# Down projection of the mixture-of-experts FFN moved to one plain fp32 matmul per pair, with its own weight loads and a new weight-split schedule

A Trainium2 kernel in raw Bass, reviewed for correctness before it was run.

## The reference

~~~python
import numpy as np
import jax
import jax.numpy as jnp
def _softmax(x, axis=-1):
    return jax.nn.softmax(x, axis=axis)
def _gelu(x):
    return jax.nn.gelu(x, approximate=True)
def _silu(x):
    return jax.nn.silu(x)
def _sigmoid(x):
    return jax.nn.sigmoid(x)
def _layernorm(x, axis=-1, eps=1e-05):
    m = jnp.mean(x, axis=axis, keepdims=True)
    v = jnp.var(x, axis=axis, keepdims=True)
    return (x - m) / jnp.sqrt(v + eps)
def _scatter_add(tgt, idx, src, axis=0):
    return tgt.at[idx].add(src)
def _segment_sum(src, seg, n):
    return jax.ops.segment_sum(src, seg, n)
kernel_name = 'mk_macaron_d1_jaxref_r8_cac156'
def setup_inputs(seed: int=0):
    np.random.seed(seed)
    _w = jnp.asarray
    def _L0_attn_setup():
        import jax, jax.numpy as jnp
        import numpy as np
        B, M, D, H, K, V = (4, 256, 128, 16, 64, 64)
        key = jax.random.key(seed)
        ks = jax.random.split(key, 5)
        return {'x': jax.random.normal(ks[0], (B, M, D), dtype=jnp.float32), 'P_q': jax.random.normal(ks[1], (H, D, K), dtype=jnp.float32) * 0.02, 'P_k': jax.random.normal(ks[2], (H, D, K), dtype=jnp.float32) * 0.02, 'P_v': jax.random.normal(ks[3], (H, D, V), dtype=jnp.float32) * 0.02, 'P_o': jax.random.normal(ks[4], (H, D, V), dtype=jnp.float32) * 0.02}
    _L0_attn_in = _L0_attn_setup()
    def _L0_ffn_setup():
        import jax, jax.numpy as jnp
        import numpy as np
        B, S, H = (2, 256, 128)
        E, F, K = (64, 64, 8)
        G, TG = (8, 4)
        SCALE = 2.5
        F_SH = 64
        def _gate(x, gate_w, gate_bias):
            scores = jax.nn.sigmoid(x @ gate_w.T)
            sc = scores + gate_bias[None, :]
            T = x.shape[0]
            group_scores = jax.lax.top_k(sc.reshape(T, G, E // G), 2)[0].sum(-1)
            _, gidx = jax.lax.top_k(group_scores, TG)
            gmask = jnp.zeros((T, G), sc.dtype).at[jnp.arange(T)[:, None], gidx].set(1.0)
            smask = jnp.repeat(gmask, E // G, axis=1)
            masked = jnp.where(smask > 0, sc, -jnp.inf)
            _, tidx = jax.lax.top_k(masked, K)
            tw = jnp.take_along_axis(scores, tidx, axis=1)
            tw = tw / (tw.sum(-1, keepdims=True) + 1e-20)
            return (tidx, tw * SCALE)
        key = jax.random.key(seed)
        ks = jax.random.split(key, 9)
        def w(k, shape, fan_in):
            return jax.random.normal(k, shape, jnp.float32) / np.float32(np.sqrt(fan_in))
        return {'hidden_states': jax.random.normal(ks[0], (B, S, H), jnp.float32), 'gate_w': w(ks[1], (E, H), H), 'gate_bias': jax.random.normal(ks[2], (E,), jnp.float32) * 0.01, 'We_gate': w(ks[3], (E, H, F), H), 'We_up': w(ks[4], (E, H, F), H), 'We_down': w(ks[5], (E, F, H), F), 'Ws_gate': w(ks[6], (H, F_SH), H), 'Ws_up': w(ks[7], (H, F_SH), H), 'Ws_down': w(ks[8], (F_SH, H), F_SH)}
    _L0_ffn_in = _L0_ffn_setup()
    _d = {'L0_attn_x': _L0_attn_in['x'], 'L0_attn_P_q': _L0_attn_in['P_q'], 'L0_attn_P_k': _L0_attn_in['P_k'], 'L0_attn_P_v': _L0_attn_in['P_v'], 'L0_attn_P_o': _L0_attn_in['P_o'], 'L0_ffn_gate_w': _L0_ffn_in['gate_w'], 'L0_ffn_gate_bias': _L0_ffn_in['gate_bias'], 'L0_ffn_We_gate': _L0_ffn_in['We_gate'], 'L0_ffn_We_up': _L0_ffn_in['We_up'], 'L0_ffn_We_down': _L0_ffn_in['We_down'], 'L0_ffn_Ws_gate': _L0_ffn_in['Ws_gate'], 'L0_ffn_Ws_up': _L0_ffn_in['Ws_up'], 'L0_ffn_Ws_down': _L0_ffn_in['Ws_down']}
    _x0 = _d['L0_attn_x']
    _d['L0_attn_x'] = jax.random.normal(jax.random.fold_in(jax.random.key(seed), 1), (16, 256, 128), dtype=_x0.dtype)
    del _x0
    return _d
def reference(L0_attn_x, L0_attn_P_q, L0_attn_P_k, L0_attn_P_v, L0_attn_P_o, L0_ffn_gate_w, L0_ffn_gate_bias, L0_ffn_We_gate, L0_ffn_We_up, L0_ffn_We_down, L0_ffn_Ws_gate, L0_ffn_Ws_up, L0_ffn_Ws_down):
    def _L0_attn_ref(x, P_q, P_k, P_v, P_o):
        import jax, jax.numpy as jnp
        import numpy as np
        B, M, D, H, K, V = (4, 256, 128, 16, 64, 64)
        Q = jnp.einsum('bmd,hdk->bhmk', x, P_q)
        Kt = jnp.einsum('bmd,hdk->bhmk', x, P_k)
        Vt = jnp.einsum('bmd,hdv->bhmv', x, P_v)
        scale = 1.0 / jnp.sqrt(jnp.asarray(K, dtype=x.dtype))
        logits = jnp.einsum('bhmk,bhnk->bhmn', Q, Kt) * scale
        m = logits.shape[-1]
        causal = jnp.tril(jnp.ones((m, m), dtype=bool))
        logits = jnp.where(causal[None, None], logits, jnp.asarray(-jnp.inf, dtype=logits.dtype))
        weights = jax.nn.softmax(logits, axis=-1)
        o = jnp.einsum('bhmn,bhnv->bhmv', weights, Vt)
        y = jnp.einsum('bhmv,hdv->bmd', o, P_o)
        return y
    def _L0_ffn_ref(hidden_states, gate_w, gate_bias, We_gate, We_up, We_down, Ws_gate, Ws_up, Ws_down):
        import jax, jax.numpy as jnp
        import numpy as np
        B, S, H = (2, 256, 128)
        E, F, K = (64, 64, 8)
        G, TG = (8, 4)
        SCALE = 2.5
        F_SH = 64
        def _gate(x, gate_w, gate_bias):
            scores = jax.nn.sigmoid(x @ gate_w.T)
            sc = scores + gate_bias[None, :]
            T = x.shape[0]
            group_scores = jax.lax.top_k(sc.reshape(T, G, E // G), 2)[0].sum(-1)
            _, gidx = jax.lax.top_k(group_scores, TG)
            gmask = jnp.zeros((T, G), sc.dtype).at[jnp.arange(T)[:, None], gidx].set(1.0)
            smask = jnp.repeat(gmask, E // G, axis=1)
            masked = jnp.where(smask > 0, sc, -jnp.inf)
            _, tidx = jax.lax.top_k(masked, K)
            tw = jnp.take_along_axis(scores, tidx, axis=1)
            tw = tw / (tw.sum(-1, keepdims=True) + 1e-20)
            return (tidx, tw * SCALE)
        b, s, h = hidden_states.shape
        x = hidden_states.reshape(-1, h).astype(jnp.float32)
        tidx, tw = _gate(x, gate_w, gate_bias)
        T = x.shape[0]
        w_dense = jnp.zeros((T, E), tw.dtype).at[jnp.arange(T)[:, None], tidx].add(tw)
        def body(acc, ws):
            wg, wu, wdn, cw = ws
            hmid = jax.nn.silu(x @ wg) * (x @ wu)
            return (acc + cw[:, None] * (hmid @ wdn), None)
        y, _ = jax.lax.scan(body, jnp.zeros_like(x), (We_gate, We_up, We_down, w_dense.T))
        y = y.reshape(b, s, h)
        shared = jax.nn.silu(hidden_states @ Ws_gate) * (hidden_states @ Ws_up) @ Ws_down
        return y + shared
    x = L0_attn_x
    x = x + 0.5 * _L0_ffn_ref(_layernorm(x, axis=-1), L0_ffn_gate_w, L0_ffn_gate_bias, L0_ffn_We_gate, L0_ffn_We_up, L0_ffn_We_down, L0_ffn_Ws_gate, L0_ffn_Ws_up, L0_ffn_Ws_down)
    x = x + _L0_attn_ref(_layernorm(x, axis=-1), L0_attn_P_q, L0_attn_P_k, L0_attn_P_v, L0_attn_P_o)
    x = x + 0.5 * _L0_ffn_ref(_layernorm(x, axis=-1), L0_ffn_gate_w, L0_ffn_gate_bias, L0_ffn_We_gate, L0_ffn_We_up, L0_ffn_We_down, L0_ffn_Ws_gate, L0_ffn_Ws_up, L0_ffn_Ws_down)
    return x
_drawn_inputs = setup_inputs
def setup_inputs(seed=0):
    import zlib
    import numpy as np
    out = dict(_drawn_inputs(seed))
    spreads = {}
    factors = {'L0_attn_P_q': 6.67, 'L0_attn_P_k': 8.0}
    for name, (base, spread) in spreads.items():
        noise = np.random.default_rng([zlib.crc32(name.encode()), seed]).standard_normal(out[name].shape)
        drawn = base * np.exp(spread * noise) if base else spread * noise
        out[name] = jnp.asarray(drawn.astype(out[name].dtype))
    for name, factor in factors.items():
        out[name] = (out[name] * factor).astype(out[name].dtype)
    return out
~~~

## The kernel before

This version passed the check below.

Parts that the change does not touch are left out, as marked.

~~~python
from contextlib import ExitStack
import concourse.bass as bass
from concourse import mybir
F32 = mybir.dt.float32
F32R = mybir.dt.float32r
BF16 = mybir.dt.bfloat16
ALU = mybir.AluOpType
ACT = mybir.ActivationFunctionType
AX_X = mybir.AxisListType.X
P = 128
D = 128
E = 64
F = 64
NG = 8
TOPK_GROUPS = 4
PAIRS = E // 2
SLOTS = PAIRS + 1
H = 16
HD = 64
SEQ = 256
CT = 4
CHUNK = CT * P
SCALE = 2.5
LN_EPS = 1e-5
OFF = -3.0e38
TAKEN = -3.3e38
MASKED = -1.0e30
LN_STEPS = 3
ROUTE_STEPS = 25
LEAD_F = 6
GROUP = 8
SPREAD = 4
PIECES_AFTER = {1: (6, 7, 8), 2: (9, 10, 11), 3: (12, 13, 14), 5: (15, 16, 17)}
LANDINGS = 6
SPLITS = {3: (3,), 4: (4,), 5: (5,), 8: (6,), 10: (7,), 11: (8,), 12: (9,), 13: (10,), 14: (11,),
          28: (12, 13, 14), 30: (15,), 31: (16,), 32: (17,)}
LEAD_A = 3
def weight_pieces(w, dr):
    pieces = []
    n = GROUP * P
    def add(hi, lo, src):
        rows, cols = hi.shape
        pieces.append((w["landing"][0:rows, len(pieces) % LANDINGS, 0:cols], hi, lo, src))
    for j in range(PAIRS // GROUP):
        c = slice(j * n, (j + 1) * n)
        experts = slice(2 * j * GROUP, 2 * (j + 1) * GROUP)
        for kind in ("wg", "wu"):
            add(w[kind + "_hi"][:, c], w[kind + "_lo"][:, c], dr[kind][experts].rearrange("e d f -> d e f"))
        add(w["wd_hi"][:, c], w["wd_lo"][:, c], dr["wd"][experts].rearrange("(n t) f h -> (t f) n h", t=2))
    c = slice(PAIRS * P, PAIRS * P + F)
    for i, (kind, src) in enumerate((("wg", "sg"), ("wu", "su"))):
        pieces.append((w["landing"][:, 0, i * F:(i + 1) * F], w[kind + "_hi"][:, c], w[kind + "_lo"][:, c], dr[src]))
    c = slice(PAIRS * P, PAIRS * P + D)
    pieces.append((w["landing"][0:F, 0, 2 * F:2 * F + D], w["wd_hi"][0:F, c], w["wd_lo"][0:F, c], dr["sd"]))
    for i, kind in enumerate(("pq", "pk", "pv")):
        pieces.append((w["landing"][:, 2 * i + 1, :], w[kind + "_hi"][:, :], w[kind + "_lo"][:, :],
                       dr[kind].rearrange("h d k -> d h k")))
    return pieces
class Parts:
    pass
def router_buffers(ctx, nc):
    def sb(name, shape, dt=F32):
        return ctx.enter_context(nc.sbuf_tensor("r_" + name, shape, dt))
    xn = sb("xn", [P, CT, D])
    stats = sb("stats", [P, CT, 6])
    moments = sb("moments", [P, CT, 2])
    veps = sb("veps", [P, CT])
    rstd = sb("rstd", [P, CT])
    hold = sb("hold", [P, 1])
    xT_hi = sb("xT_hi", [P, 2 * CHUNK], F32R)
    xT_lo = sb("xT_lo", [P, 2 * CHUNK], F32R)
    mixT = sb("mixT", [P, CHUNK // 2])
    yT = sb("yT", [P, CHUNK])
    score = sb("score", [P, CT * E])
    biased = sb("biased", [P, CT * E])
# ... lines 76 to 94 left out
def router(ctx, nc, tag, w, x_all, mix_rows, b):
    def sem(name):
        return ctx.enter_context(nc.semaphore(tag + name))
# ... lines 98 to 127 left out
    def on_scalar(act, misc):
        def xT_high(n):
            act.wait_ge(xn_turned, n + 1)
            nc.scalar.copy(xT_hi[:, half(n, CHUNK)], misc[:, :]).then_inc(xT_hi_done, 1)
        def sigmoid(n):
            act.wait_ge(logits_done, 2 * n + 1)
# ... lines 134 to 140 left out
        def copy_mixT(n):
            act.wait_ge(mix_turned, n + 1)
            if not (isinstance(n, int) and n == 0):
                act.wait_ge(mix_stored, 32 * n)
            nc.scalar.copy(mixT[:, :], misc[:, 0:CHUNK // 2]).then_inc(mixT_done, 1)
        return xT_high, sigmoid, copy_score, copy_mixT
    def on_vector(dve, misc):
# ... lines 148 to 175 left out
        def xT_low(n):
            dve.wait_ge(xT_hi_done, n + 1)
            nc.vector.tensor_tensor(xT_lo[:, half(n, CHUNK)], misc[:, :],
                                    xT_hi[:, half(n, CHUNK)].bitcast(F32), ALU.subtract).then_inc(xT_lo_done, 1)
        def route(n, i):
            tt, V = nc.vector.tensor_tensor, nc.vector
# ... lines 182 to 259 left out
        return ln_moments, ln_apply, xT_low, route
    def on_gpsimd(pool):
        veps, moments, rstd = b.veps, b.moments, b.rstd
        def rstd_of(n):
            pool.wait_ge(ln_step, LN_STEPS * n + 2)
            nc.gpsimd.tensor_tensor(veps[:, :], moments[:, :, 1], w["eps"][:, 0:veps.shape[1]], ALU.add)\
                .then_inc(rstd_step, 1)
            pool.wait_ge(rstd_step, 2 * n + 1)
            if not (isinstance(n, int) and n == 0):
                pool.wait_ge(ln_step, LN_STEPS * n)
            nc.gpsimd.tensor_tensor(rstd[:, :], veps[:, :], w["minus_half"][:, :], ALU.pow).then_inc(rstd_step, 1)
        return rstd_of
    def on_sync(sp):
        def store_mix(n):
            sp.wait_ge(mixT_done, n + 1)
            row = mix_rows[n] if isinstance(n, int) else mix_rows[bass.ds(n, 1)].rearrange("a e t -> (a e) t")
            row = row.rearrange("e (j h t) -> e h j t", h=2, t=P)
# ... lines 277 to 287 left out
def tiles(c):
    return slice(c * CT, (c + 1) * CT) if isinstance(c, int) else bass.ds(c * CT, CT)
def half(c, width):
    o = (c % 2) * width
    return slice(o, o + width) if isinstance(c, int) else bass.ds(o, width)
def ffn(nc, tag, w, x_all, psum, mix_rows, b, route_by, rows=None, load=None, out=None):
    NC = x_all.shape[1] // CT
    gate_bank, up_bank = psum[0:3], psum[3:6]
    acc, misc = psum[6], psum[7]
    with ExitStack() as ctx:
        def sb(name, shape, dt=F32):
            return ctx.enter_context(nc.sbuf_tensor(tag + name, shape, dt))
        def sem(name):
            return ctx.enter_context(nc.semaphore(tag + name))
        mix_wide = sb("mix_wide", [P, 2, SPREAD, CHUNK])
        hid = sb("hid", [P, 3, CHUNK])
        hid_hi = sb("hid_hi", [P, 3, CHUNK], F32R)
        hid_lo = sb("hid_lo", [P, 3, CHUNK], F32R)
        gate_done, up_done, down_done = sem("gate_done"), sem("up_done"), sem("down_done")
        silu_done, gated, weighted = sem("silu_done"), sem("gated"), sem("weighted")
        hid_hi_done, hid_lo_done = sem("hid_hi_done"), sem("hid_lo_done")
        yT_done, y_turned, x_updated = sem("yT_done"), sem("y_turned"), sem("x_updated")
        mix_spread = [sem("mix_spread0"), sem("mix_spread1")]
        first_spread = sem("first_spread")
        stored = sem("stored")
        if load:
            x, dr = load
            pieces = weight_pieces(w, dr)
            gw_raw = sb("gw_raw", [E, D])
            attn_piece, shared_piece = len(pieces) - 3, len(pieces) - 6
            landed = [sem(f"landed{n}") for n in range(len(pieces))]
            x_first, x_rest, gw_landed, bias_landed, po_landed = (
                sem(n) for n in ("x_first", "x_rest", "gw_landed", "bias_landed", "po_landed"))
            hi_split, lo_split, gw_turned, gw_split = sem("hi_split"), sem("lo_split"), sem("gw_turned"), sem("gw_split")
            po_turned, po_copied = sem("po_turned"), sem("po_copied")
            const_step, ident_ready, earlier_ready, padded, wd_padded = (
                sem(n) for n in ("const_step", "ident_ready", "earlier_ready", "padded", "wd_padded"))
        GROUPS = PAIRS // SPREAD
        xT_hi, xT_lo, yT = b.xT_hi, b.xT_lo, b.yT
        xT_lo_done, score_done, mixT_done, mix_stored = (
            route_by.xT_lo_done, route_by.score_done, route_by.mixT_done, route_by.mix_stored)
        MOMENTS, APPLY, TURN_XN, LOGITS, TURN_LOGITS, ROUTE_FROM, TURN_MIX = 6, 7, 9, 11, 13, 14, 27
        TURN_PO = (20, 22)
        def place(c, q):
            return (c, q) if q < SLOTS else (c + 1, q - SLOTS)
        def splits(c, q):
            return SPLITS.get(q, ()) if load and isinstance(c, int) and c == 0 else ()
        def body(engine_slot, c, last):
            for q in range(LEAD_F, SLOTS + LEAD_F):
                if not last or q < SLOTS + 5:
                    engine_slot(c, q, last)
        def run(engine, engine_slot):
# ... lines 340 to 348 left out
        def _(pe):
            turn_xn, logits, turn_logits, turn_mix = route_by.on_tensor(pe, misc)
            turn_row = rows.on_tensor(pe, misc) if rows else None
            def turn_gw():
                pe.wait_ge(ident_ready, 1)
                pe.wait_ge(gw_landed, 16)
                nc.tensor.transpose(acc[:, 0:E], gw_raw[:, :], w["ident"][0:E, 0:E]).then_inc(gw_turned, 1)
            def turn_po(i):
                if i == 0:
                    pe.wait_ge(po_landed, 16)
                    pe.wait_ge(score_done, 4)
                else:
                    pe.wait_ge(po_copied, i)
                for j in range(4):
                    mm = nc.tensor.transpose(misc[:, j * P:(j + 1) * P], w["po"][:, (4 * i + j) * P:(4 * i + j + 1) * P],
                                             w["ident"][:, :])
                mm.then_inc(po_turned, 1)
            def three(bank, kind, p, rhs_hi, rhs_lo, start=True, stop=True):
                hi, lo = w[kind + "_hi"][:, p * P:(p + 1) * P], w[kind + "_lo"][:, p * P:(p + 1) * P]
                nc.tensor.matmul(bank[:, :], hi, rhs_hi, start=start, stop=False)
                nc.tensor.matmul(bank[:, :], lo, rhs_hi, start=False, stop=False)
                return nc.tensor.matmul(bank[:, :], hi, rhs_lo, start=False, stop=stop)
            def up(c, p):
                first = isinstance(c, int) and c == 0
                xh, xl = xT_hi[:, half(c, CHUNK)], xT_lo[:, half(c, CHUNK)]
                if p == 0:
                    pe.wait_ge(xT_lo_done, c + 1)
                g, u = gate_bank[p % 3], up_bank[p % 3]
                if p >= 3 or not first:
                    pe.wait_ge(silu_done, SLOTS * c + p - 2)
                if load and first and p % GROUP == 0:
                    pe.wait_ge(lo_split, 3 * (p // GROUP) + 1)
                    if p == PAIRS:
                        pe.wait_ge(padded, 2)
                three(g, "wg", p, xh, xl).then_inc(gate_done, 1)
                if p >= 3 or not first:
                    pe.wait_ge(gated, SLOTS * c + p - 2)
                if load and first and p % GROUP == 0:
                    pe.wait_ge(lo_split, 3 * (p // GROUP) + 2)
                three(u, "wu", p, xh, xl).then_inc(up_done, 1)
            def down(c, p):
                pe.wait_ge(hid_lo_done, SLOTS * c + p + 1)
                if p == 0 and not (isinstance(c, int) and c == 0):
                    pe.wait_ge(yT_done, c)
                if load and isinstance(c, int) and c == 0 and p % GROUP == 0:
                    pe.wait_ge(lo_split, 3 * (p // GROUP) + 3)
                    if p == PAIRS:
                        pe.wait_ge(wd_padded, 2)
                three(acc, "wd", p, hid_hi[:, p % 3, :], hid_lo[:, p % 3, :],
                      start=(p == 0), stop=(p == PAIRS)).then_inc(down_done, 1)
            def turn_y(c, last):
                pe.wait_ge(yT_done, c + 1)
                pe.wait_ge(mixT_done, c + 1 if last else c + 2)
                for j in range(CT):
                    mm = nc.tensor.transpose(misc[:, j * P:(j + 1) * P], yT[:, j * P:(j + 1) * P], w["ident"][:, :])
                mm.then_inc(y_turned, 1)
            def slot(c, q, last):
                if q < SLOTS or not last:
                    up(*place(c, q))
                if 3 <= q < SLOTS + 3 or (q >= SLOTS + 3 and not last):
                    down(*place(c, q - 3))
                if not last and q >= LEAD_F:
                    if q == TURN_XN:
# ... lines 412 to 422 left out
                if rows and last and q == TURN_XN:
                    pe.wait_ge(rows.ln_step, LN_STEPS)
                    turn_row()
                if q == SLOTS + 4:
                    if rows and last:
                        pe.wait_ge(rows.xT_lo_done, 1)
# ... lines 429 to 438 left out
            if load:
                turn_mix(0)
            run(pe, slot)
        @block.scalar
        def _(act):
            xT_high, sigmoid, copy_score, copy_mixT = route_by.on_scalar(act, misc)
            row_high = rows.on_scalar(act, misc) if rows else None
            def weight_high(n):
                act.wait_ge(landed[n], 16)
                raw, hi, _, _ = pieces[n]
                nc.scalar.copy(hi, raw).then_inc(hi_split, 1)
            def copy_po(i):
                act.wait_ge(po_turned, i + 1)
                nc.scalar.copy(w["po"][:, 4 * i * P:4 * (i + 1) * P], misc[:, :]).then_inc(po_copied, 1)
            def silu(c, p):
                act.wait_ge(gate_done, SLOTS * c + p + 1)
                if p >= 3 or not (isinstance(c, int) and c == 0):
                    act.wait_ge(hid_lo_done, SLOTS * c + p - 2)
                nc.scalar.activation(hid[:, p % 3, :], gate_bank[p % 3][:, :], ACT.Silu).then_inc(silu_done, 1)
            def high(c, p):
                if p == PAIRS:
                    act.wait_ge(gated, SLOTS * (c + 1))
                else:
                    act.wait_ge(weighted, PAIRS * c + p + 1)
                if p >= 3 or not (isinstance(c, int) and c == 0):
                    act.wait_ge(down_done, SLOTS * c + p - 2)
                nc.scalar.copy(hid_hi[:, p % 3, :], hid[:, p % 3, :]).then_inc(hid_hi_done, 1)
            def copy_y(c):
                act.wait_ge(down_done, SLOTS * (c + 1))
                nc.scalar.mul(yT[:, :], acc[:, :], 0.5).then_inc(yT_done, 1)
            def slot(c, q, last):
                if q == SLOTS + 3:
                    copy_y(c)
                if q < SLOTS or not last:
                    silu(*place(c, q))
                if 1 <= q < SLOTS + 1 or (q >= SLOTS + 1 and not last):
                    high(*place(c, q - 1))
                if not last and q >= LEAD_F:
                    if q == TURN_XN:
                        xT_high(c + 1)
                    if q == LOGITS:
                        sigmoid(c + 1)
                    if q == TURN_LOGITS:
                        copy_score(c + 1)
                    if load and isinstance(c, int) and c == 0 and q in TURN_PO:
                        copy_po(TURN_PO.index(q))
# ... lines 485 to 488 left out
                for n in splits(c, q):
                    weight_high(n)
            if load:
                act.wait_ge(gw_turned, 1)
                nc.scalar.copy(w["gw_hi"][:, 0:E], acc[:, 0:E]).then_inc(gw_split, 1)
                xT_high(0)
                weight_high(0)
                weight_high(1)
                sigmoid(0)
                copy_score(0)
                weight_high(2)
            for p in range(3):
                silu(0, p)
            if load:
                copy_mixT(0)
            high(0, 0)
            high(0, 1)
            run(act, slot)
        @block.vector
        def _(dve):
            ln_moments, ln_apply, xT_low, route = route_by.on_vector(dve, misc)
            row_moments, row_apply, row_low = rows.on_vector(dve, misc) if rows else (None, None, None)
            def weight_low(n):
                dve.wait_ge(hi_split, n + 1)
                raw, hi, lo, _ = pieces[n]
                nc.vector.tensor_tensor(lo, raw, hi.bitcast(F32), ALU.subtract).then_inc(lo_split, 1)
            def gated_product(c, p):
                dve.wait_ge(silu_done, SLOTS * c + p + 1)
                dve.wait_ge(up_done, SLOTS * c + p + 1)
                nc.vector.tensor_tensor(hid[:, p % 3, :], up_bank[p % 3][:, :], hid[:, p % 3, :], ALU.mult)\
                    .then_inc(gated, 1)
            def weighted_product(c, p):
                dve.wait_ge(gated, SLOTS * c + p + 1)
                g = p // SPREAD
                first = isinstance(c, int) and c == 0
                if first and p == 0:
                    dve.wait_ge(first_spread, 32)
                elif p % SPREAD == 0 or (first and p == 1):
                    dve.wait_ge(mix_spread[g % 2], 32 * (c * (GROUPS // 2) + g // 2 + 1))
                nc.vector.tensor_tensor(hid[:, p % 3, :], mix_wide[:, g % 2, p % SPREAD, :], hid[:, p % 3, :],
                                        ALU.mult).then_inc(weighted, 1)
            def update_x(c):
                dve.wait_ge(y_turned, c + 1)
                t = x_all[:, tiles(c), :].rearrange("p t d -> p (t d)")
                nc.vector.tensor_tensor(t, misc[:, :], t, ALU.add).then_inc(x_updated, 1)
            def slot(c, q, last):
                routing = not last and ROUTE_FROM <= q <= ROUTE_FROM + ROUTE_STEPS // 2
                if q < SLOTS or not last:
                    n, p = place(c, q)
                    gated_product(n, p)
                    if routing:
                        route(c + 1, 2 * (q - ROUTE_FROM))
                    if p < PAIRS:
                        weighted_product(n, p)
                    if routing:
                        route(c + 1, 2 * (q - ROUTE_FROM) + 1)
                if not last and q >= LEAD_F:
# ... lines 546 to 551 left out
                    if q == TURN_XN:
                        xT_low(c + 1)
                if q == SLOTS + 4:
                    update_x(c)
                if rows and last:
                    if q == MOMENTS:
                        row_moments(0)
                    if q == APPLY:
                        row_apply(0)
                    if q == TURN_XN:
                        row_low(0, 0)
                for n in splits(c, q):
                    weight_low(n)
            if load:
                for kind in ("wd_hi", "wd_lo"):
                    nc.vector.memset(w[kind][F:P, PAIRS * P:SLOTS * P].bitcast(F32), 0.0).then_inc(wd_padded, 1)
                dve.wait_ge(x_first, 16)
                ln_moments(0)
                ln_apply(0)
                dve.wait_ge(gw_split, 1)
                nc.vector.tensor_tensor(w["gw_lo"][:, 0:E], acc[:, 0:E], w["gw_hi"][:, 0:E].bitcast(F32),
                                        ALU.subtract).then_inc(gw_split, 1)
                xT_low(0)
                weight_low(0)
                weight_low(1)
                dve.wait_ge(bias_landed, 16)
                for i in range(ROUTE_STEPS):
                    if i == 9:
                        dve.wait_ge(earlier_ready, 1)
                    route(0, i)
                weight_low(2)
            for p in range(3):
                gated_product(0, p)
            for p in range(3):
                weighted_product(0, p)
            run(dve, slot)
        @block.gpsimd
        def _(pool):
            rstd_of = route_by.on_gpsimd(pool)
            def first_constants():
                nc.gpsimd.memset(w["ident"][:, :], 0.0).then_inc(const_step, 1)
                pool.wait_ge(const_step, 1)
                nc.gpsimd.affine_select(out=w["ident"][:, :], in_=w["ident"][:, :], compare_op=ALU.not_equal,
                                        fill=1.0, base=0, pattern=[[-1, P]], channel_multiplier=1)\
                    .then_inc(ident_ready, 1)
                nc.gpsimd.memset(w["minus_half"][:, :], -0.5).then_inc(const_step, 1)
                nc.gpsimd.memset(w["eps"][:, :], LN_EPS).then_inc(const_step, 1)
                nc.gpsimd.memset(w["gw_hi"][:, E:P].bitcast(F32), 0.0).then_inc(const_step, 1)
                nc.gpsimd.memset(w["gw_lo"][:, E:P].bitcast(F32), 0.0).then_inc(padded, 1)
                pool.wait_ge(const_step, 3)
            def other_constants():
                earlier = w["earlier"][:, :].rearrange("p (g h) -> p g h", g=NG)
                nc.gpsimd.memset(w["earlier"][:, :], 1.0).then_inc(const_step, 1)
                pool.wait_ge(const_step, 5)
                nc.gpsimd.affine_select(out=earlier, in_=earlier, compare_op=ALU.is_gt, fill=0.0, base=0,
                                        pattern=[[1, NG], [-1, NG]], channel_multiplier=0).then_inc(earlier_ready, 1)
                for kind in ("wg_hi", "wg_lo", "wu_hi", "wu_lo"):
                    m = nc.gpsimd.memset(w[kind][:, PAIRS * P + F:SLOTS * P].bitcast(F32), 0.0)
                m.then_inc(padded, 1)
                nc.gpsimd.memset(w["mask"][:, :], 0.0).then_inc(const_step, 1)
                nc.gpsimd.memset(w["ident_b"][:, :], 0.0).then_inc(const_step, 1)
                pool.wait_ge(const_step, 7)
                mask = w["mask"][:, :].rearrange("p (a b) -> p a b", a=2)
                nc.gpsimd.affine_select(out=mask, in_=mask, compare_op=ALU.is_ge, fill=MASKED, base=0,
                                        pattern=[[0, 2], [-1, P]], channel_multiplier=1)
                nc.gpsimd.affine_select(out=w["ident_b"][:, :], in_=w["ident_b"][:, :], compare_op=ALU.not_equal,
                                        fill=1.0, base=0, pattern=[[-1, P]], channel_multiplier=1)
            def low(c, p):
                pool.wait_ge(hid_hi_done, SLOTS * c + p + 1)
                nc.gpsimd.tensor_tensor(hid_lo[:, p % 3, :], hid[:, p % 3, :],
                                        hid_hi[:, p % 3, :].bitcast(F32), ALU.subtract).then_inc(hid_lo_done, 1)
            def slot(c, q, last):
                if q < SLOTS or not last:
                    low(*place(c, q))
                if not last and q == MOMENTS:
                    rstd_of(c + 1)
                if rows and last and q == MOMENTS:
                    rows.on_gpsimd(pool)(0)
            if load:
                first_constants()
                rstd_of(0)
                other_constants()
            for p in range(3):
                low(0, p)
            run(pool, slot)
        @block.sync
        def _(sp):
            store_mix = route_by.on_sync(sp)
            def spread(n, g):
                if g == 0:
                    sp.wait_ge(mix_stored, 32 * (n + 1))
                if g >= 2 or not (isinstance(n, int) and n == 0):
                    sp.wait_ge(weighted, PAIRS * n + SPREAD * (g - 1))
                rows = mix_rows[n] if isinstance(n, int) else mix_rows[bass.ds(n, 1)].rearrange("a e t -> (a e) t")
                group = rows[2 * SPREAD * g:2 * SPREAD * (g + 1), :].rearrange("(a p h) t -> a h p t", a=1, h=2)
                at = 0
                if isinstance(n, int) and n == 0 and g == 0:
                    at = 1
                    for h in range(2):
                        sp.dma_start(mix_wide[h * F:(h + 1) * F, 0, 0:1, :],
                                     group[:, h, 0:1, :].to_broadcast([F, 1, CHUNK])).then_inc(first_spread, 16)
                for h in range(2):
                    sp.dma_start(mix_wide[h * F:(h + 1) * F, g % 2, at:SPREAD, :],
                                 group[:, h, at:SPREAD, :].to_broadcast([F, SPREAD - at, CHUNK]))\
                        .then_inc(mix_spread[g % 2], 16)
            def store_x(c):
                sp.wait_ge(x_updated, c + 1)
                sp.dma_start(out[:, tiles(c), :], x_all[:, tiles(c), :]).then_inc(stored, 16)
            def piece(n):
                raw, _, _, src = pieces[n]
                if n >= attn_piece:
                    sp.wait_ge(lo_split, shared_piece)
                elif n >= shared_piece:
                    sp.wait_ge(lo_split, LANDINGS + 1)
                elif n >= LANDINGS:
                    sp.wait_ge(lo_split, n - LANDINGS + 1)
                if len(src.shape) == 3:
                    raw = raw.rearrange("p (a b) -> p a b", b=src.shape[2])
                sp.dma_start(raw, src).then_inc(landed[n], 16)
            def chunk(n):
                if load or not (isinstance(n, int) and n == 0):
                    store_mix(n)
                for g in range(GROUPS):
# ... lines 675 to 677 left out
                    if load and isinstance(n, int) and n == 0:
                        if g == 1:
                            sp.dma_start(x_all[:, CT:, :], x[:, CT:, :]).then_inc(x_rest, 16)
                        for m in PIECES_AFTER.get(g, ()):
                            piece(m)
                        if g == 4:
                            sp.dma_start(w["po"][:, :].rearrange("d (h v) -> d h v", v=HD),
                                         dr["po"].rearrange("h d v -> d h v")).then_inc(po_landed, 16)
            if load:
                sp.dma_start(x_all[:, 0:CT, :], x[:, 0:CT, :]).then_inc(x_first, 16)
                sp.dma_start(gw_raw[:, :], dr["gw"]).then_inc(gw_landed, 16)
                sp.dma_start(w["bias"][:, :], dr["gb"]).then_inc(bias_landed, 16)
                for n in range(LANDINGS):
                    piece(n)
            chunk(0)
            with sp.Fori(1, NC) as n:
                chunk(n)
            if out is not None:
                store_x(NC - 1)
                sp.wait_ge(stored, 16 * NC)
            sp.wait_ge(mix_stored, 32 * NC)
def row_norm(ctx, nc, w, x_all):
    TB = SEQ // P
    def sb(name, shape, dt=F32):
        return ctx.enter_context(nc.sbuf_tensor("n_" + name, shape, dt))
    def sem(name):
        return ctx.enter_context(nc.semaphore("n_" + name))
# ... lines 705 to 709 left out
    xT_lo = sb("xT_lo", [P, 2, SEQ], F32R)
    ln_step, rstd_step, xn_turned = sem("ln_step"), sem("rstd_step"), sem("xn_turned")
    xT_hi_done, xT_lo_done = sem("xT_hi_done"), sem("xT_lo_done")
    def row_tiles(b):
        return slice(b * TB, (b + 1) * TB) if isinstance(b, int) else bass.ds(b * TB, TB)
# ... lines 715 to 720 left out
    def on_scalar(act, bank):
        def xT_high(n, side):
            act.wait_ge(xn_turned, n + 1)
            nc.scalar.copy(xT_hi[:, side, :], bank[:, 0:SEQ]).then_inc(xT_hi_done, 1)
        return xT_high
    def on_vector(dve, bank):
# ... lines 727 to 744 left out
        def xT_low(n, side):
            dve.wait_ge(xT_hi_done, n + 1)
            nc.vector.tensor_tensor(xT_lo[:, side, :], bank[:, 0:SEQ], xT_hi[:, side, :].bitcast(F32),
                                    ALU.subtract).then_inc(xT_lo_done, 1)
        return ln_moments, ln_apply, xT_low
    def on_gpsimd(pool):
        def rstd_of(n):
            pool.wait_ge(ln_step, LN_STEPS * n + 2)
            nc.gpsimd.tensor_tensor(veps[:, :], moments[:, :, 1], w["eps"][:, 0:veps.shape[1]], ALU.add)\
                .then_inc(rstd_step, 1)
            pool.wait_ge(rstd_step, 2 * n + 1)
            nc.gpsimd.tensor_tensor(rstd[:, :], veps[:, :], w["minus_half"][:, 0:TB], ALU.pow)\
                .then_inc(rstd_step, 1)
# ... lines 758 to 763 left out
def attention(nc, w, x_all, banks, psum, rows, ahead):
    TB = SEQ // P
    NB = x_all.shape[1] // TB
    QUADS = H // 4
    STEPS = 2 * QUADS
    NPB = P + SEQ
# ... lines 770 to 774 left out
    with ExitStack() as ctx:
        def sb(name, shape, dt=F32):
            return ctx.enter_context(nc.sbuf_tensor("a_" + name, shape, dt))
        def sem(name):
            return ctx.enter_context(nc.semaphore("a_" + name))
# ... lines 780 to 795 left out
        MOMENTS, TURN_XN, LOGITS, TURN_LOGITS, TURN_MIX = 3, 4, 5, 6, 9
        ROUTES = {6: range(0, 6), 7: range(6, 13), 8: range(13, ROUTE_STEPS)}
# ... lines 798 to 811 left out
        def _(pe):
# ... lines 813 to 872 left out
            def turn_prob(c, k, g, live):
                s, _ = at(c, k)
                pe.wait_ge(normed, 2 * s + (1 if g == 0 else 2))
                if g == 0 and live:
                    pe.wait_ge(q_read, s + 2)
# ... lines 878 to 889 left out
            def weigh_values(c, k, live, last):
                s, _ = at(c, k)
                i = k % 2
                pe.wait_ge(v_read, s + 2 if live else s + 1)
                pe.wait_ge(oT_done, s)
                if last and k + 1 == TURN_XN:
# ... lines 896 to 973 left out
        def _(act):
# ... lines 975 to 1007 left out
            def copy_y(c, k):
                _, b = at(c, k)
                act.wait_ge(out_done, QUADS * b)
                nc.scalar.copy(yT[:, :], acc[:, 0:SEQ]).then_inc(yT_done, 1)
            def slot(c, k, last):
                soft = k >= 1 and (k - 1 < STEPS or not last)
# ... lines 1014 to 1035 left out
        def _(dve):
# ... lines 1037 to 1052 left out
            def normalise(c, k, pair):
                s, _ = at(c, k)
                i = k % 2
                dve.wait_ge(exp_done, 2 * s + pair + 1)
                nc.vector.reciprocal(inv[:, i, pair, :, :], mass[:, i, pair, :, :]).then_inc(inv_done, 1)
                dve.wait_ge(inv_done, 2 * s + pair + 1)
                for h in range(2):
# ... lines 1060 to 1071 left out
            def maxima(c, k, pair):
# ... lines 1073 to 1080 left out
                nc.vector.tensor_scalar(bias[:, i, pair, :, :], top[:, i, pair, :, :], -HD ** -0.5, None,
                                        ALU.mult).then_inc(bias_done, 1)
            def update_x(c, k):
                _, b = at(c, k)
                dve.wait_ge(y_turned, b)
                t = x_all[:, row_tiles(b - 1), :].rearrange("p t d -> p (t d)")
                nc.vector.tensor_tensor(t, acc[:, SEQ:2 * SEQ], t, ALU.add).then_inc(x_updated, 1)
            def slot(c, k, last):
                live = k < STEPS or not last
# ... lines 1090 to 1122 left out
        @block.gpsimd
        def _(pool):
            rstd_of = rows.on_gpsimd(pool)
            with pool.Fori(1, NB) as n:
                rstd_of(n)
            ahead.on_gpsimd(pool)(0)
        @block.sync
        def _(sp):
            ahead.on_sync(sp)(0)
def macaron(nc, x, P_q, P_k, P_v, P_o, gate_w, gate_bias, We_gate, We_up, We_down, Ws_gate, Ws_up, Ws_down, out):
    B, M, _ = x.shape
    tiles = B * M // P
    dr = {"pq": P_q, "pk": P_k, "pv": P_v, "po": P_o, "gw": gate_w, "wg": We_gate, "wu": We_up, "wd": We_down,
          "sg": Ws_gate, "su": Ws_up, "sd": Ws_down,
          "gb": gate_bias.rearrange("(a e) -> a e", a=1).to_broadcast([P, E])}
    x_v = x.rearrange("b (t p) d -> p (b t) d", p=P)
    out_v = out.rearrange("b (t p) d -> p (b t) d", p=P)
    mix_rows = nc.dram_tensor("mix_rows", (tiles // CT, E, CHUNK), F32, kind="Internal").ap()
    with ExitStack() as ctx:
        def sb(name, shape, dt=F32):
            return ctx.enter_context(nc.sbuf_tensor(name, shape, dt))
        x_all = sb("x_all", [P, tiles, D])
        w = {}
        for kind in ("wg", "wu", "wd"):
            for part in ("_hi", "_lo"):
                w[kind + part] = sb(kind + part, [P, SLOTS * P], F32R)
        with nc.sbuf_tensor("landing", [P, LANDINGS, H * HD], F32) as landing:
            w["landing"] = landing
        for kind in ("pq", "pk", "pv"):
            for part in ("_hi", "_lo"):
                w[kind + part] = sb(kind + part, [P, H * HD], F32R)
        w["po"] = sb("po", [P, H * HD])
        w["gw_hi"], w["gw_lo"] = sb("gw_hi", [P, P], F32R), sb("gw_lo", [P, P], F32R)
        w["bias"] = sb("gate_bias", [P, E])
        w["ident"] = sb("ident", [P, P])
        w["ident_b"] = sb("ident_b", [P, P], BF16)
# ... lines 1159 to 1162 left out
        banks = ctx.enter_context(nc.psum_tensor("banks", [P, 8 * 512], F32))
# ... lines 1164 to 1166 left out
        rows = row_norm(ctx, nc, w, x_all)
        ffn(nc, "f1_", w, x_all, psum, mix_rows, b, first, rows=rows, load=(x_v, dr))
        attention(nc, w, x_all, banks, psum, rows, second)
        ffn(nc, "f2_", w, x_all, psum, mix_rows, b, second, out=out_v)
_INS = ["L0_attn_x", "L0_attn_P_q", "L0_attn_P_k", "L0_attn_P_v", "L0_attn_P_o", "L0_ffn_gate_w", "L0_ffn_gate_bias",
        "L0_ffn_We_gate", "L0_ffn_We_up", "L0_ffn_We_down", "L0_ffn_Ws_gate", "L0_ffn_Ws_up", "L0_ffn_Ws_down"]
def kernel(**inputs):
# ... lines 1174 to 1179 left out
    for name in _INS:
        a = _np.ascontiguousarray(inputs[name])
        arrays[f"in_{name}"] = a
        args.append(nc.dram_tensor(f"in_{name}", a.shape, _mybir.dt.from_np(a.dtype), kind="ExternalInput").ap())
    x = arrays["in_L0_attn_x"]
    out = nc.dram_tensor("out_0", x.shape, _mybir.dt.from_np(x.dtype), kind="ExternalOutput").ap()
# ... lines 1186 to 1189 left out
~~~

## The change

The down projection no longer splits its weights and the hidden activations into two f32r parts with three matmuls. It keeps `w["wd"]` and `hid` in fp32 and issues one fp32 matmul per expert pair, so the `high` copies on the scalar engine and the `low` subtractions on GpSimd disappear. The down weights are loaded straight into `w["wd"]`, each piece with its own semaphore, without passing through the landing slots. Most of the remaining 13 split pieces get new landing, issue or split times, and the change as a whole frees SBUF and engine time.

~~~diff
--- before.py
+++ after.py
@@ -29,12 +29,13 @@
 ROUTE_STEPS = 25
 LEAD_F = 6
 GROUP = 8
 SPREAD = 4
-PIECES_AFTER = {1: (6, 7, 8), 2: (9, 10, 11), 3: (12, 13, 14), 5: (15, 16, 17)}
+HIDS = 3
+PIECES_AFTER = {1: (6, 7), 5: (8, 9, 10, 11, 12)}
 LANDINGS = 6
-SPLITS = {3: (3,), 4: (4,), 5: (5,), 8: (6,), 10: (7,), 11: (8,), 12: (9,), 13: (10,), 14: (11,),
-          28: (12, 13, 14), 30: (15,), 31: (16,), 32: (17,)}
+SPLITS = {4: (2,), 5: (3,), 10: (4,), 12: (5,), 14: (6,), 16: (7,),
+          28: (8, 9), 30: (10,), 31: (11,), 32: (12,)}
 LEAD_A = 3
 def weight_pieces(w, dr):
     pieces = []
     n = GROUP * P
@@ -45,17 +46,23 @@
         c = slice(j * n, (j + 1) * n)
         experts = slice(2 * j * GROUP, 2 * (j + 1) * GROUP)
         for kind in ("wg", "wu"):
             add(w[kind + "_hi"][:, c], w[kind + "_lo"][:, c], dr[kind][experts].rearrange("e d f -> d e f"))
-        add(w["wd_hi"][:, c], w["wd_lo"][:, c], dr["wd"][experts].rearrange("(n t) f h -> (t f) n h", t=2))
     c = slice(PAIRS * P, PAIRS * P + F)
     for i, (kind, src) in enumerate((("wg", "sg"), ("wu", "su"))):
         pieces.append((w["landing"][:, 0, i * F:(i + 1) * F], w[kind + "_hi"][:, c], w[kind + "_lo"][:, c], dr[src]))
-    c = slice(PAIRS * P, PAIRS * P + D)
-    pieces.append((w["landing"][0:F, 0, 2 * F:2 * F + D], w["wd_hi"][0:F, c], w["wd_lo"][0:F, c], dr["sd"]))
     for i, kind in enumerate(("pq", "pk", "pv")):
         pieces.append((w["landing"][:, 2 * i + 1, :], w[kind + "_hi"][:, :], w[kind + "_lo"][:, :],
                        dr[kind].rearrange("h d k -> d h k")))
+    return pieces
+def down_pieces(w, dr):
+    pieces = []
+    n = GROUP * P
+    for j in range(PAIRS // GROUP):
+        experts = slice(2 * j * GROUP, 2 * (j + 1) * GROUP)
+        pieces.append((w["wd"][:, j * n:(j + 1) * n].rearrange("p (a b) -> p a b", b=D),
+                       dr["wd"][experts].rearrange("(n t) f h -> (t f) n h", t=2)))
+    pieces.append((w["wd"][0:F, PAIRS * P:PAIRS * P + D], dr["sd"]))
     return pieces
 class Parts:
     pass
 def router_buffers(ctx, nc):
@@ -299,23 +306,22 @@
             return ctx.enter_context(nc.sbuf_tensor(tag + name, shape, dt))
         def sem(name):
             return ctx.enter_context(nc.semaphore(tag + name))
         mix_wide = sb("mix_wide", [P, 2, SPREAD, CHUNK])
-        hid = sb("hid", [P, 3, CHUNK])
-        hid_hi = sb("hid_hi", [P, 3, CHUNK], F32R)
-        hid_lo = sb("hid_lo", [P, 3, CHUNK], F32R)
+        hid = sb("hid", [P, HIDS, CHUNK])
         gate_done, up_done, down_done = sem("gate_done"), sem("up_done"), sem("down_done")
         silu_done, gated, weighted = sem("silu_done"), sem("gated"), sem("weighted")
-        hid_hi_done, hid_lo_done = sem("hid_hi_done"), sem("hid_lo_done")
         yT_done, y_turned, x_updated = sem("yT_done"), sem("y_turned"), sem("x_updated")
         mix_spread = [sem("mix_spread0"), sem("mix_spread1")]
         first_spread = sem("first_spread")
         stored = sem("stored")
         if load:
             x, dr = load
             pieces = weight_pieces(w, dr)
             gw_raw = sb("gw_raw", [E, D])
-            attn_piece, shared_piece = len(pieces) - 3, len(pieces) - 6
+            wd_pieces = down_pieces(w, dr)
+            attn_piece, shared_piece = len(pieces) - 3, len(pieces) - 5
+            wd_landed = [sem(f"wd_landed{n}") for n in range(len(wd_pieces))]
             landed = [sem(f"landed{n}") for n in range(len(pieces))]
             x_first, x_rest, gw_landed, bias_landed, po_landed = (
                 sem(n) for n in ("x_first", "x_rest", "gw_landed", "bias_landed", "po_landed"))
             hi_split, lo_split, gw_turned, gw_split = sem("hi_split"), sem("lo_split"), sem("gw_turned"), sem("gw_split")
@@ -376,27 +382,30 @@
                 g, u = gate_bank[p % 3], up_bank[p % 3]
                 if p >= 3 or not first:
                     pe.wait_ge(silu_done, SLOTS * c + p - 2)
                 if load and first and p % GROUP == 0:
-                    pe.wait_ge(lo_split, 3 * (p // GROUP) + 1)
+                    pe.wait_ge(lo_split, 2 * (p // GROUP) + 1)
                     if p == PAIRS:
                         pe.wait_ge(padded, 2)
                 three(g, "wg", p, xh, xl).then_inc(gate_done, 1)
                 if p >= 3 or not first:
                     pe.wait_ge(gated, SLOTS * c + p - 2)
                 if load and first and p % GROUP == 0:
-                    pe.wait_ge(lo_split, 3 * (p // GROUP) + 2)
+                    pe.wait_ge(lo_split, 2 * (p // GROUP) + 2)
                 three(u, "wu", p, xh, xl).then_inc(up_done, 1)
             def down(c, p):
-                pe.wait_ge(hid_lo_done, SLOTS * c + p + 1)
+                if p == PAIRS:
+                    pe.wait_ge(gated, SLOTS * (c + 1))
+                else:
+                    pe.wait_ge(weighted, PAIRS * c + p + 1)
                 if p == 0 and not (isinstance(c, int) and c == 0):
                     pe.wait_ge(yT_done, c)
                 if load and isinstance(c, int) and c == 0 and p % GROUP == 0:
-                    pe.wait_ge(lo_split, 3 * (p // GROUP) + 3)
+                    pe.wait_ge(wd_landed[p // GROUP], 16)
                     if p == PAIRS:
-                        pe.wait_ge(wd_padded, 2)
-                three(acc, "wd", p, hid_hi[:, p % 3, :], hid_lo[:, p % 3, :],
-                      start=(p == 0), stop=(p == PAIRS)).then_inc(down_done, 1)
+                        pe.wait_ge(wd_padded, 1)
+                nc.tensor.matmul(acc[:, :], w["wd"][:, p * P:(p + 1) * P], hid[:, p % HIDS, :],
+                                 start=(p == 0), stop=(p == PAIRS)).then_inc(down_done, 1)
             def turn_y(c, last):
                 pe.wait_ge(yT_done, c + 1)
                 pe.wait_ge(mixT_done, c + 1 if last else c + 2)
                 for j in range(CT):
@@ -444,36 +453,28 @@
             xT_high, sigmoid, copy_score, copy_mixT = route_by.on_scalar(act, misc)
             row_high = rows.on_scalar(act, misc) if rows else None
             def weight_high(n):
                 act.wait_ge(landed[n], 16)
+                if n == attn_piece:
+                    act.wait_ge(lo_split, attn_piece)
                 raw, hi, _, _ = pieces[n]
                 nc.scalar.copy(hi, raw).then_inc(hi_split, 1)
             def copy_po(i):
                 act.wait_ge(po_turned, i + 1)
                 nc.scalar.copy(w["po"][:, 4 * i * P:4 * (i + 1) * P], misc[:, :]).then_inc(po_copied, 1)
             def silu(c, p):
                 act.wait_ge(gate_done, SLOTS * c + p + 1)
-                if p >= 3 or not (isinstance(c, int) and c == 0):
-                    act.wait_ge(hid_lo_done, SLOTS * c + p - 2)
-                nc.scalar.activation(hid[:, p % 3, :], gate_bank[p % 3][:, :], ACT.Silu).then_inc(silu_done, 1)
-            def high(c, p):
-                if p == PAIRS:
-                    act.wait_ge(gated, SLOTS * (c + 1))
-                else:
-                    act.wait_ge(weighted, PAIRS * c + p + 1)
-                if p >= 3 or not (isinstance(c, int) and c == 0):
-                    act.wait_ge(down_done, SLOTS * c + p - 2)
-                nc.scalar.copy(hid_hi[:, p % 3, :], hid[:, p % 3, :]).then_inc(hid_hi_done, 1)
+                if p >= HIDS or not (isinstance(c, int) and c == 0):
+                    act.wait_ge(down_done, SLOTS * c + p - HIDS + 1)
+                nc.scalar.activation(hid[:, p % HIDS, :], gate_bank[p % 3][:, :], ACT.Silu).then_inc(silu_done, 1)
             def copy_y(c):
                 act.wait_ge(down_done, SLOTS * (c + 1))
                 nc.scalar.mul(yT[:, :], acc[:, :], 0.5).then_inc(yT_done, 1)
             def slot(c, q, last):
                 if q == SLOTS + 3:
                     copy_y(c)
                 if q < SLOTS or not last:
                     silu(*place(c, q))
-                if 1 <= q < SLOTS + 1 or (q >= SLOTS + 1 and not last):
-                    high(*place(c, q - 1))
                 if not last and q >= LEAD_F:
                     if q == TURN_XN:
                         xT_high(c + 1)
                     if q == LOGITS:
@@ -495,15 +496,12 @@
                 weight_high(0)
                 weight_high(1)
                 sigmoid(0)
                 copy_score(0)
-                weight_high(2)
             for p in range(3):
                 silu(0, p)
             if load:
                 copy_mixT(0)
-            high(0, 0)
-            high(0, 1)
             run(act, slot)
         @block.vector
         def _(dve):
             ln_moments, ln_apply, xT_low, route = route_by.on_vector(dve, misc)
@@ -514,9 +512,9 @@
                 nc.vector.tensor_tensor(lo, raw, hi.bitcast(F32), ALU.subtract).then_inc(lo_split, 1)
             def gated_product(c, p):
                 dve.wait_ge(silu_done, SLOTS * c + p + 1)
                 dve.wait_ge(up_done, SLOTS * c + p + 1)
-                nc.vector.tensor_tensor(hid[:, p % 3, :], up_bank[p % 3][:, :], hid[:, p % 3, :], ALU.mult)\
+                nc.vector.tensor_tensor(hid[:, p % HIDS, :], up_bank[p % 3][:, :], hid[:, p % HIDS, :], ALU.mult)\
                     .then_inc(gated, 1)
             def weighted_product(c, p):
                 dve.wait_ge(gated, SLOTS * c + p + 1)
                 g = p // SPREAD
@@ -524,9 +522,9 @@
                 if first and p == 0:
                     dve.wait_ge(first_spread, 32)
                 elif p % SPREAD == 0 or (first and p == 1):
                     dve.wait_ge(mix_spread[g % 2], 32 * (c * (GROUPS // 2) + g // 2 + 1))
-                nc.vector.tensor_tensor(hid[:, p % 3, :], mix_wide[:, g % 2, p % SPREAD, :], hid[:, p % 3, :],
+                nc.vector.tensor_tensor(hid[:, p % HIDS, :], mix_wide[:, g % 2, p % SPREAD, :], hid[:, p % HIDS, :],
                                         ALU.mult).then_inc(weighted, 1)
             def update_x(c):
                 dve.wait_ge(y_turned, c + 1)
                 t = x_all[:, tiles(c), :].rearrange("p t d -> p (t d)")
@@ -562,10 +560,9 @@
                         row_low(0, 0)
                 for n in splits(c, q):
                     weight_low(n)
             if load:
-                for kind in ("wd_hi", "wd_lo"):
-                    nc.vector.memset(w[kind][F:P, PAIRS * P:SLOTS * P].bitcast(F32), 0.0).then_inc(wd_padded, 1)
+                nc.vector.memset(w["wd"][F:P, PAIRS * P:SLOTS * P], 0.0).then_inc(wd_padded, 1)
                 dve.wait_ge(x_first, 16)
                 ln_moments(0)
                 ln_apply(0)
                 dve.wait_ge(gw_split, 1)
@@ -578,9 +575,8 @@
                 for i in range(ROUTE_STEPS):
                     if i == 9:
                         dve.wait_ge(earlier_ready, 1)
                     route(0, i)
-                weight_low(2)
             for p in range(3):
                 gated_product(0, p)
             for p in range(3):
                 weighted_product(0, p)
@@ -615,25 +611,17 @@
                 nc.gpsimd.affine_select(out=mask, in_=mask, compare_op=ALU.is_ge, fill=MASKED, base=0,
                                         pattern=[[0, 2], [-1, P]], channel_multiplier=1)
                 nc.gpsimd.affine_select(out=w["ident_b"][:, :], in_=w["ident_b"][:, :], compare_op=ALU.not_equal,
                                         fill=1.0, base=0, pattern=[[-1, P]], channel_multiplier=1)
-            def low(c, p):
-                pool.wait_ge(hid_hi_done, SLOTS * c + p + 1)
-                nc.gpsimd.tensor_tensor(hid_lo[:, p % 3, :], hid[:, p % 3, :],
-                                        hid_hi[:, p % 3, :].bitcast(F32), ALU.subtract).then_inc(hid_lo_done, 1)
             def slot(c, q, last):
-                if q < SLOTS or not last:
-                    low(*place(c, q))
                 if not last and q == MOMENTS:
                     rstd_of(c + 1)
                 if rows and last and q == MOMENTS:
                     rows.on_gpsimd(pool)(0)
             if load:
                 first_constants()
                 rstd_of(0)
                 other_constants()
-            for p in range(3):
-                low(0, p)
             run(pool, slot)
         @block.sync
         def _(sp):
             store_mix = route_by.on_sync(sp)
@@ -686,10 +674,17 @@
             if load:
                 sp.dma_start(x_all[:, 0:CT, :], x[:, 0:CT, :]).then_inc(x_first, 16)
                 sp.dma_start(gw_raw[:, :], dr["gw"]).then_inc(gw_landed, 16)
                 sp.dma_start(w["bias"][:, :], dr["gb"]).then_inc(bias_landed, 16)
-                for n in range(LANDINGS):
+                def down_piece(n):
+                    sp.dma_start(*wd_pieces[n]).then_inc(wd_landed[n], 16)
+                piece(0)
+                piece(1)
+                down_piece(0)
+                for n in range(2, LANDINGS):
                     piece(n)
+                for n in range(1, len(wd_pieces)):
+                    down_piece(n)
             chunk(0)
             with sp.Fori(1, NC) as n:
                 chunk(n)
             if out is not None:
@@ -1142,11 +1137,12 @@
         def sb(name, shape, dt=F32):
             return ctx.enter_context(nc.sbuf_tensor(name, shape, dt))
         x_all = sb("x_all", [P, tiles, D])
         w = {}
-        for kind in ("wg", "wu", "wd"):
+        for kind in ("wg", "wu"):
             for part in ("_hi", "_lo"):
                 w[kind + part] = sb(kind + part, [P, SLOTS * P], F32R)
+        w["wd"] = sb("wd", [P, SLOTS * P])
         with nc.sbuf_tensor("landing", [P, LANDINGS, H * HD], F32) as landing:
             w["landing"] = landing
         for kind in ("pq", "pk", "pv"):
             for part in ("_hi", "_lo"):
~~~

## The check

The check is the build for the chip, then a run in the instruction-level simulator with its race detector on. The run must end, and the outputs must be finite and agree with the reference within bounds. The ways it can end:

A. it passes
B. a data race: two accesses to the same memory (SBUF, PSUM or DRAM) that nothing orders, a PSUM bank conflict among them
C. a semaphore race: a wait that different increments can meet, or an increment or clear that is not ordered with a wait and can change what the wait sees
D. deadlock or hang: instructions wait on each other for ever, whether the build finds the cycle, the simulator stops, or the run times out
E. NaN or inf turns up in an output or on the way
F. wrong values: finite, but they differ from the reference by more than the check allows
G. a read of memory that was never written or still holds another tile's data, or an access out of bounds
H. the build refuses the kernel: no space, an operand or instruction that the hardware rules do not allow, or a check of the builder such as low-precision accumulation
I. the chip stops the program with an error

## The review, before the run

**Piece numbering.** `weight_pieces` now yields gate/up pieces 0..7, shared 8 and 9, and attention 10..12. So `shared_piece = 13-5 = 8` and `attn_piece = 10`. `up(0,p)` at p=0,8,16,24,32 waits `2*(p//GROUP)+1` and `+2`, which is 1/2 up to 9/10 and matches that order. `SPLITS` lists 2..12 in ascending order after the prologue's 0 and 1, so `hi_split >= n+1` still names piece n.

**Landing reuse.**
- Pieces 6 and 7 reuse slots 0 and 1, and wait `lo_split` 1 and 2.
- Pieces 8 and 9 go to slot 0 after `lo_split >= 7`, when piece 6 is fully read.
- Pieces 10..12 go to slots 1, 3 and 5 after `lo_split >= 8`, which covers pieces 7, 3 and 5.

**Aliasing.** The freed landing area is 24 KiB, the size of the six 4 KiB attention tensors that follow it. `pq_hi` therefore lies on slot 0, where shared pieces 8 and 9 sit. The new `act.wait_ge(lo_split, attn_piece)` requires 10 low splits before that write. It also covers slots 2 and 4 for `pk_hi` and `pv_hi`. The in-place `lo = raw - hi` in slots 1, 3 and 5 follows `hi_split`.

**`hid` rotation.** `silu(c,p)` waits `down_done >= SLOTS*c + p - 2`, so down(p-3) has finished. SLOTS is 33, divisible by HIDS = 3, so the rotation is continuous across chunks. The DVE product waits `silu_done`. The weighting waits `gated`. The PE waits `weighted >= PAIRS*c+p+1`, or `gated >= SLOTS*(c+1)` for the shared slot, which has no weighting. Every reader and writer is chained.

**Deadlock, steady state.** PE slot q runs up(q), needing silu and gated of q-3, then down(q-3), needing weighted q-3. silu(q) needs gate(q) and down(q-3). No cycle arises. At the chunk edge, slot 36 runs `copy_y(c)` before silu(c+1,3); down(c+1,0) waits `yT_done`, and silu(c+1,3) waits that down.

**Deadlock, first chunk.** SP after g=5 waits for low split 7, at DVE slot 16. DVE does not need spread(0,6) until p=24. Pieces 8 and 9 are therefore issued well before slot 28. The scalar wait at slot 30 needs DVE slot 28, which needs only earlier scalar work.

**Down weights.** Four DMAs fill columns 0..4095, and `sd` fills rows 0..63 of the last block. DVE zeroes rows 64..127, and one `wd_padded` increment meets `wait_ge(wd_padded, 1)`. `wd_landed[p // GROUP]` has indices 0..4 for five pieces, each on its own semaphore and each waited for 16. The layout `(t f) n h` matches the gate/up column order. The region has no earlier user in the kernel.

**Orderings that ran through `hid_hi_done` and `hid_lo_done`.** `copy_po(1)` before turn_mix(1) on the `misc` bank is still implied: up(0,26) waits silu(0,23), issued after that copy. The read of `acc` for `gw_lo` precedes weighted(0,0) in DVE order. The GpSimd norm steps keep their own `ln_step` and `rstd_step` waits.

**Operands.** Both sides are fp32. The moving size is 512 and the output is one 2 KiB bank, within the limits in the Trainium skill (TensorE: Matmul & The Clock Gate). `start` on p=0 and `stop` on p=32 keep one accumulation group in `acc`. SBUF use falls. Semaphore use falls too: 13+5 landing semaphores replace 18, and two others go.

**Numerics.** A full fp32 product should be at least as accurate as three f32r products that drop lo·lo. A near-tie in the second routing could still flip, though the earlier version had the same exposure.

**Least trusted place.** The landing area overlaid by the attention tensors deserves the least trust, since DMA, scalar and vector all write there. The waits above close it on every slot. Unshown lines that relied on a removed wait are the residual risk.

Chances: A 86%, B 5%, C 1%, D 2%, E 0.5%, F 2.5%, G 1%, H 1.5%, I 0.5%.

Forecast: A

## The result

The version passed the check. It also gave the right result on a Trainium2 chip.

## Why

The version passed and also gave the right result on the chip. No run with a part left out is shown, so the reasons below come from counting the code.

**Landing slots and attention weights.** `landing` is released before the six attention tensors are allocated, and the sizes match. Assuming the allocator reuses the freed range in order, `pq_hi` takes slot 0, where shared pieces 8 and 9 land. DVE reads those bytes in `weight_low(8)` and `weight_low(9)` at the end of its slot 28. The scalar engine writes `pq_hi` in `weight_high(10)` at its slot 30.

In the earlier version the removed `high(0, 29)`, also at scalar slot 30, waited for 30 weighted products. DVE reaches that count in its slot 29, after the split work of slot 28. In the new version `silu(0, 30)` waits for `gate_done >= 31` and `down_done >= 28`, which on DVE reach back no further than the weighting of p=27. That comes before DVE's slot 28 splits. The DMA of piece 10 asks `lo_split` for no more than 8.

The added `act.wait_ge(lo_split, attn_piece)` waits for 10 low splits and restores the order. Of the waits printed, no other one covers it. Leaving it out would allow a write of `pq_hi` during the low split of the shared weights (not run).

**Split counts.** There are now two split pieces per group, and `up` waits `2 * (p // GROUP) + 1` and `+ 2`. Pieces 2 and 3 are split low in DVE slots 4 and 5, before `up(0, 8)` needs counts 3 and 4.

With the old factor 3, `up(0, 8)` would wait for count 5 before its second product. Count 5 is piece 4, which DVE splits at the end of slot 10, after `gated_product(0, 10)`. That product needs `up(0, 10)`, which stands behind `up(0, 8)` in PE order. PE and DVE would wait for each other (not run).

**`hid`.** Scalar, DVE and PE now share this one buffer. `act.wait_ge(down_done, SLOTS * c + p - HIDS + 1)` makes `silu(0, 3)` wait for count 1, so `down(0, 0)` has finished with slot 0. With 33 slots per chunk and three buffers the rotation stays in step. One less in the formula would wait for 0. `gate_done` would not help, because PE issues `up(0, 3)` before `down(0, 0)` (not run).

Before the matmul, PE waits for `weighted`, or for `gated` in the shared slot. Both products write in place on DVE, and the second waits for the first.

**Down weights.** Every `down_piece` has its own semaphore, and `down` waits for 16 on `wd_landed[p // GROUP]`, with indices 0 to 4 for five pieces. The last piece writes rows 0 to 63 and the memset writes rows 64 to 127, so they do not overlap. There is one memset now, and the wait is `pe.wait_ge(wd_padded, 1)`. The old count of 2 would never have been met (not run).

**`acc`.** DVE reads `acc` for `gw_lo` before it issues `weighted_product(0, 0)`. `down(0, 0)` waits for that product, so the read precedes the first accumulation. Later chunks wait for `yT_done`.

**Numerics.** Both operands are fp32, and one start and one stop frame 33 matmuls in one bank. The runs show that the result is within bounds. They do not show the size of the error, or whether it improved.

## On a chip

A pass in the simulator is not in itself a result on silicon; here the version also gave the right result on a chip. The direct loads are covered by design, because the Trainium skill page "DMA: Bandwidth & Descriptors" says that only the full 16 means all data landed and asks for one semaphore per transfer in flight, which `wd_landed[n]` follows. Whether other inputs or repeated runs behave the same rests on nothing shown.

## The review in hindsight

The forecast was right. The deciding step was the aliasing paragraph, which placed `pq_hi` on slot 0 and matched it to `act.wait_ge(lo_split, attn_piece)`. The review also named this the place of least trust and closed it with a count of 10.

That step could have gone further. It did not say which removed wait used to give the order, nor that `silu(0, 30)` reaches back only to p=27. That comparison shows that no other printed wait gives the order, so on the printed code the new wait is needed.

There is one slip in "SP after g=5 waits for low split 7, at DVE slot 16". Count 7 is piece 6, which `SPLITS` puts in slot 14. Slot 16 gives count 8, which pieces 10 to 12 wait for. Both slots come before DVE needs `spread(0, 6)` at p=24, so the conclusion stands.

## What to carry to other kernels

When a stage is deleted, list every order that its waits carried by the way, including orders between buffers that the stage never touched, and find the line that carries each one now. When the number of pieces changes, recount each semaphore formula against the position in program order where every increment is made. When one buffer takes over from several, work the reuse wait for the first reused slot and for a chunk boundary with real numbers.
